# A change to a kernel

A Trainium2 kernel in raw Bass. Each change is traced through the code before it is run; then its result is given, and at the end why.

## The inputs

The reference program's inputs, by name, type and shape:

~~~text
x: float32 [1024, 512]
src: int32 [17408]
dst: int32 [17408]
L0_gnn_W_rel1: float32 [512, 512]
L0_gnn_b_rel1: float32 [512]
L0_gnn_W_root1: float32 [512, 512]
L0_gnn_W_lin1: float32 [512, 512]
L0_gnn_b_lin1: float32 [512]
L0_gnn_W_rel2: float32 [512, 512]
L0_gnn_b_rel2: float32 [512]
L0_gnn_W_root2: float32 [512, 512]
L0_gnn_W_lin2: float32 [512, 512]
L0_gnn_b_lin2: float32 [512]
L0_mix_ln1_s: float32 [2, 512]
L0_mix_ln1_b: float32 [2, 512]
L0_mix_Wq: float32 [2, 512, 512]
L0_mix_bq: float32 [2, 512]
L0_mix_Wk: float32 [2, 512, 512]
L0_mix_bk: float32 [2, 512]
L0_mix_Wv: float32 [2, 512, 512]
L0_mix_bv: float32 [2, 512]
L0_mix_Wo: float32 [2, 512, 512]
L0_mix_bo: float32 [2, 512]
L0_mix_proj: float32 [2, 256, 64]
L0_mix_ln2_s: float32 [2, 512]
L0_mix_ln2_b: float32 [2, 512]
L0_mix_W1: float32 [2, 512, 2048]
L0_mix_b1: float32 [2, 2048]
L0_mix_W2: float32 [2, 2048, 512]
L0_mix_b2: float32 [2, 512]
L0_ffn_router_w: float32 [512, 8]
L0_ffn_w1: float32 [8, 512, 32]
L0_ffn_b1: float32 [8, 32]
L0_ffn_w2: float32 [8, 32, 512]
L0_ffn_b2: float32 [8, 512]
L0_ffn_gamma: float32 [8, 512]
L0_ffn_beta: float32 [8, 512]
~~~

## The kernel

This version passes the check below. Parts that the changes do not touch are left out, as marked.

~~~python
import concourse.bass as bass
from concourse import mybir
from contextlib import ExitStack
N, D, P = 1024, 512, 128
NT, KT = N // P, D // P
H = 2
NH, DH, M = 8, 64, 256
MT = M // P
E_TOT = 2 * 8192 + 1024
EC = E_TOT // P
EXP, EF = 8, 32
FC = 4
LAYERS = 2
EPS_LN, EPS_MOE, EPS_K = 1e-5, 1e-6, 1e-4
DN = float(DH) ** -0.25
SLOTS, PIECES = 4, 2
MIX_SLOTS = 4 + 2 * FC
GNN_SLOTS = 4
N_SLOTS = LAYERS * MIX_SLOTS + LAYERS * GNN_SLOTS
BANKS = 4
f32, f32r = mybir.dt.float32, mybir.dt.float32r
bf16, f16, i32, u32 = mybir.dt.bfloat16, mybir.dt.float16, mybir.dt.int32, mybir.dt.uint32
RMAX = bass.bass_isa.ReduceOp.max
ALU, ACT, AX = mybir.AluOpType, mybir.ActivationFunctionType, mybir.AxisListType
def numbered(names):
    return {name: i for i, name in enumerate(names)}
STEPS = NH // 2 * (NT // 2)
MIX_A = numbered(
# ... lines 29 to 49 left out
def ring_v_attention():
    for what, g in attention_order():
        if what == "ddk":
            yield from (("ddk", g, s, j) for s in range(NT // 2) for j in range(2))
        elif what != "ddq":
            yield from ((what, g, j) for j in range(2))
FFN_ORDER = [("f", 0), ("f", 1), ("g", 0), ("f", 2), ("g", 1), ("f", 3), ("g", 2), ("g", 3)]
MIX_V = numbered(
# ... lines 58 to 63 left out
)
NA, NV = len(MIX_A), len(MIX_V)
assert NA % BANKS == 0 and NV % BANKS == 0
MIX_SPLIT = numbered([n for n in MIX_A if n[0] in ("n1", "o", "n2", "f")])
NS = len(MIX_SPLIT)
MIX_W = numbered(["q", "k", "v", "o"] + [w for w in FFN_ORDER])
GNN_A = numbered([(w, h, m) for w in ("g", "l") for h in range(H) for m in range(KT)])
GNN_V = numbered([("p", t) for t in range(NT)])
def build(nc, x, ends_c, wstream, cols, rows, projt, gcols, b1col, small, w2, ident_c, headmask_c,
          repl_c, iota_c, iota8_c, out):
    ctx = ExitStack()
    with ctx:
        sem = lambda name: ctx.enter_context(nc.semaphore(name))
        sb = lambda name, shape, dt=f32: ctx.enter_context(nc.sbuf_tensor(name, shape, dt))
        ident = sb("ident", [P, P])
        iota8 = sb("iota8", [P, EXP])
        repl = sb("repl", [EXP, 2 * P])
        headmask = sb("headmask", [P, 2])
        proj_sb = sb("proj_sb", [P, M])
# ... lines 83 to 91 left out
        nhalf = sb("nhalf", [P, 2 * NT])
        kmax = sb("kmax", [P, NH // 2, 2, NT // 2])
        kmax1 = sb("kmax1", [P, NH // 2, 2])
        kall = sb("kall", [P, NH // 2, 2])
        nkall = sb("nkall", [P, NH // 2, 2])
        kbias = sb("kbias", [P, NH // 2, 2, NT])
        qmax = sb("qmax", [P, STEPS, 2, 2])
        qbias = sb("qbias", [P, STEPS, 2, 2])
        rden = sb("rden", [P, STEPS, 2, 2])
        KB = 1024
        offs, top = {}, nc.sbuf_base
        for name, size in [("slots", 64 * KB), ("stage", 8 * KB), ("xm", 16 * KB), ("ht", 32 * KB), ("q", 16 * KB),
                           ("k", 16 * KB), ("v", 16 * KB + 256), ("nat", 16 * KB), ("work", 8 * KB), ("rows", 6 * KB)]:
            offs[name] = top
            top += size
        arena = sb("arena", [P, (top - offs["slots"]) // 4])
        at = lambda name, shape, dt, region, skip=0: nc.alloc_sbuf_tensor_at(name, shape, dt, offset=offs[region] + skip)
        Whi = at("w_hi", [P, SLOTS, KT, 512], f32r, "slots")
        Wlo = at("w_lo", [P, SLOTS, KT, 512], f32r, "slots", 32 * KB)
        stage = at("stage", [P, 2, 1024], f32, "stage")
        Xm = at("xm", [P, NT, D], f32, "xm")
        hT = at("ht_hi", [P, KT, N], f32r, "ht"), at("ht_lo", [P, KT, N], f32r, "ht", 16 * KB)
        qT = at("q_t", [P, KT, N], f32, "q")
        kT = at("k_t", [P, KT, N], f32, "k")
        V = at("v_sb", [P, NT, NH // 2, 2 * (DH + 1)], f32, "v")
        nat = at("nat", [P, NT, D], f32, "nat")
        sq = at("sq", [P, 2, 512], f32, "nat")
        expk = at("expk", [P, 2, NT, M], f32, "nat")
        work = at("work", [P, 4, 512], f32, "work")
        rows_sb = at("rows_sb", [P, 3, D], f32, "rows")
        fT = [(at("f0_hi", [P, KT, N], f32r, "q"), at("f0_lo", [P, KT, N], f32r, "k")),
              (at("f1_hi", [P, KT, N], f32r, "v"), at("f1_lo", [P, KT, N], f32r, "v", 16 * KB))]
        xg = at("xg", [P, NT, D], f32, "q")
        AT = at("adj_t", [P, NT, N], f32r, "q")
        Pr = at("p_hi", [P, NT, D], f32r, "v"), at("p_lo", [P, NT, D], f32r, "v", 16 * KB)
        ends_i = at("ends_i", [P, 2, EC], i32, "rows")
        ends_f = at("ends_f", [P, 2, EC], f32, "rows", 2 * EC * 4)
        hot_src = at("hot_src", [P, 2, N], bf16, "v")
        hot_dst = at("hot_dst", [P, 2, P], bf16, "v", 4 * KB)
        iota = at("iota", [P, N], f16, "v", 5 * KB)
        zeros = at("zeros", [P, P], bf16, "v", 7 * KB)
        adj_nat = at("adj_nat", [P, 2, 512], f32, "v", 8 * KB)
        hsum = at("hsum", [P, KT, N], f32, "q")
        Xf = at("xf", [P, NT, D], f32, "k")
        h1 = at("h1", [P, 2, N], f32, "q")
        small_sb = at("small_sb", [EXP, 3, D], f32, "q", 8 * KB)
        hm = [at(f"hm{k}", [P, 2, N], f32, "v", 8 * KB * k) for k in range(2)]
        hotT = [at(f"hot_t{k}", [EXP, N], f32, "v", 16 * KB + 256 + 4 * KB * k) for k in range(3)]
        w2_sb = at("w2_sb", [P, 2, D], f32, "v", 28 * KB + 256)
        zz = [at(f"z{k}", [P, NT, D], f32, "ht", 16 * KB * k) for k in range(2)]
        logit = at("logit", [P, NT, EXP], f32, "work")
        best = at("best", [P, NT, 8], f32, "work", 256)
# ... lines 144 to 150 left out
        psA = ctx.enter_context(nc.psum_tensor("ps_a", [P, BANKS, 512], f32))
        psV = ctx.enter_context(nc.psum_tensor("ps_v", [P, BANKS, 512], f32))
        a_full, a_empty = sem("a_full"), sem("a_empty")
        v_full, v_empty = sem("v_full"), sem("v_empty")
        consts_in, x_in, par_in, ends_in = (sem(s) for s in
            ("consts_in", "x_in", "par_in", "ends_in"))
# ... lines 157 to 160 left out
        normed = sem("normed")
        var_ready, eps_added, rstd_ready = sem("var_ready"), sem("eps_added"), sem("rstd_ready")
        kmax_ready, kall_ready, kbias_ready = sem("kmax_ready"), sem("kall_ready"), sem("kbias_ready")
        expk_done, expk_eps = sem("expk_done"), sem("expk_eps")
        qbias_ready = sem("qbias_ready")
        bias_added = sem("bias_added")
        v_chain = sem("v_chain")
        p_chain = sem("p_chain")
        hot_ready, hot_used = sem("hot_ready"), sem("hot_used")
        adj_full, adj_copied, adj_turned, adj_done = (sem(s) for s in
            ("adj_full", "adj_copied", "adj_turned", "adj_done"))
        gate_in, gate_exp = sem("gate_in"), sem("gate_exp")
        hots_ready, y_ready, stored = sem("hots_ready"), sem("y_ready"), sem("stored")
        rows_in, moe_in = sem("rows_in"), sem("moe_in")
        w_high, high, p_high = sem("w_high"), sem("high"), sem("p_high")
        held = sem("held")
        stats_done, x_normed, nkall_done = sem("stats_done"), sem("x_normed"), sem("nkall_done")
        qmax_done, rden_done, ends_done = sem("qmax_done"), sem("rden_done"), sem("ends_done")
        A_BASE, V_BASE, S_BASE = LAYERS * NA, LAYERS * NV, LAYERS * NS
        GA_T = A_BASE
        GA = GA_T + H * KT
        MA_T = GA + LAYERS * 16
        MA_H = MA_T + H * KT
        GV = V_BASE
        GV_X = GV + LAYERS * NT
        MV_L = GV_X + NT
        MV_O = MV_L + 1
        MV_R = MV_O + 6
        MV_Z = MV_R + 8
        MV_G = MV_Z + 2 * NT
        SP_T = S_BASE
        SP_G = SP_T + H * KT
        SP_M = SP_G + LAYERS * 16
        NORM_X, NORM_MIX = 0, 2 * NT
        NORM_G = LAYERS * NORM_MIX
        NORM_M = NORM_G + NT
        LN_MIX, LN_G, LN_M, LN_Y = 2, 2 + 4 * LAYERS, 4 + 4 * LAYERS, 6 + 4 * LAYERS
        W_GNN = LAYERS * MIX_SLOTS
        def free(i):
            return i + 1
        def done(i):
            return i + (1 + BANKS)
        def hold(engine):
            engine.sem_inc(held, 1)
        def nodes(t):
            return slice(t * P, (t + 1) * P)
        def half(h):
            return slice(h * 512, (h + 1) * 512)
        block = ctx.enter_context(nc.Block())
        @block.sync
        def _(sp):
            sp.dma_start(ident[:], ident_c).then_inc(consts_in, 16)
            sp.dma_start(headmask[:], headmask_c).then_inc(consts_in, 16)
            sp.dma_start(gcol_sb[:], gcols).then_inc(consts_in, 16)
            sp.dma_start(b1_sb[:], b1col).then_inc(consts_in, 16)
            sp.dma_start(iota8[:], iota8_c).then_inc(consts_in, 16)
            sp.dma_start(repl[:], repl_c).then_inc(consts_in, 16)
            for j in range(PIECES):
                sp.dma_start(stage[:, j, :], wstream[0, j]).then_inc(w_in[j], 16)
            with sp.Fori(1, N_SLOTS) as s:
                for j in range(PIECES):
                    sp.wait_ge(w_split, s * PIECES + (j - 1))
                    sp.dma_start(stage[:, j, :], wstream[s, j]).then_inc(w_in[j], 16)
            for t in range(NT):
                sp.wait_ge(v_empty, done(MV_G + 2 * NT + t))
                sp.dma_start(out[t * P:(t + 1) * P, :], Xm[:, t, :]).then_inc(stored, 16)
            sp.wait_ge(stored, 16 * NT)
        @block.tensor
        def _(pe):
            def mm3(ps, left, right, first, last):
                nc.tensor.matmul(ps, left[0], right[0], start=first, stop=False)
                nc.tensor.matmul(ps, left[0], right[1], start=False, stop=False)
                return nc.tensor.matmul(ps, left[1], right[0], start=False, stop=last)
            def part(tensors, k, columns):
                return tensors[0][:, k, columns], tensors[1][:, k, columns]
            def weight(slot, k, columns=slice(0, 512)):
                return Whi[:, slot, k, columns], Wlo[:, slot, k, columns]
            def bank_a(i, base=0):
                pe.wait_ge(a_empty, base + free(i))
                return psA[:, i % BANKS, :]
            def bank_v(i, base=0):
                pe.wait_ge(v_empty, base + free(i))
                return psV[:, i % BANKS, :]
            def turn(ps, sources, full):
                for n, source in enumerate(sources):
                    last = nc.tensor.transpose(ps[:, nodes(n)], source, ident[:])
                last.then_inc(full, 1)
            def into_t(w, right, m, h, ps):
                for k in range(KT):
                    last = mm3(ps, w(k, nodes(m)), part(right, k, half(h)), k == 0, k == KT - 1)
                return last
            def into_nat(w, left, t, ps):
                for k in range(KT):
                    last = mm3(ps, part(left, k, nodes(t)), w(k), k == 0, k == KT - 1)
                return last
            def slot_of(n):
                return lambda k, columns=slice(0, 512): weight(n, k, columns)
            pe.wait_ge(consts_in, 96)
            def mix_layer(L):
                a0, v0, s0 = L * NA, L * NV, L * NS
                def bank(ring, name):
                    return bank_a(MIX_A[name], a0) if ring == "a" else bank_v(MIX_V[name], v0)
                def written_a(name):
                    pe.wait_ge(a_empty, a0 + done(MIX_A[name]))
                def written_v(name):
                    pe.wait_ge(v_empty, v0 + done(MIX_V[name]))
                def weight_slot(name):
                    pe.wait_ge(w_split, L * (MIX_SLOTS * PIECES) + (MIX_W[name] + 1) * PIECES)
                    return slot_of(MIX_W[name] % SLOTS)
                def need_split(name):
                    pe.wait_ge(split, s0 + done(MIX_SPLIT[name]))
                def turn_normed(which):
                    for h in range(H):
                        pe.wait_ge(normed, L * NORM_MIX + (NT * (which - 1) + 4 * (h + 1)))
                        for k in range(KT):
                            turn(bank("a", (f"n{which}", h, k)), [nat[:, 4 * h + n, nodes(k)] for n in range(4)], a_full)
                turn_normed(1)
                def diag(w, m, h):
                    i = w * 8 + m * H + h
                    ps = bank("v", ("diag", w, m, h))
                    pe.wait_ge(sq_ready, L * 16 + (i + 1))
                    for n in range(4):
                        last = nc.tensor.matmul(ps[:, 2 * n:2 * n + 2], sq[:, i % 2, nodes(n)], headmask[:],
                                                start=True, stop=True)
                    last.then_inc(v_full, 1)
# ... lines 286 to 297 left out
                def scores(source, pair, s, banks, full):
                    for n in range(2):
                        for j in range(2):
                            head = slice(DH * j, DH * (j + 1))
                            last = nc.tensor.matmul(banks[j][:, M * n:M * (n + 1)],
                                                    source[head, pair, nodes(2 * s + n)], proj_sb[head, :],
                                                    start=True, stop=True)
                            if n == 1:
                                last.then_inc(full, 1)
                def ddk(pair):
                    for s in range(NT // 2):
                        scores(kT, pair, s, [bank("v", ("ddk", pair, s, j)) for j in range(2)], v_full)
# ... lines 310 to 350 left out
                for t in range(NT):
                    need_split(("o", t // 4, KT - 1))
                    into_nat(slot, hT, t, bank("v", ("wo", t))).then_inc(v_full, 1)
                turn_normed(2)
                for kind, c in FFN_ORDER:
                    slot = weight_slot((kind, c))
                    if kind == "f":
                        for m in range(KT):
                            for h in range(H):
                                need_split(("n2", h, KT - 1))
                                into_t(slot, hT, m, h, bank("a", ("f", c, m, h))).then_inc(a_full, 1)
                    else:
                        need_split(("f", c, KT - 1, H - 1))
                        for t in range(NT):
                            into_nat(slot, fT[c % 2], t, bank("v", ("g", c, t))).then_inc(v_full, 1)
            with pe.Fori(0, LAYERS) as L:
                mix_layer(L)
            for h in range(H):
                pe.wait_ge(normed, NORM_G + 4 * (h + 1))
                for k in range(KT):
                    turn(bank_a(GA_T + h * KT + k), [xg[:, 4 * h + n, nodes(k)] for n in range(4)], a_full)
            pe.wait_ge(v_empty, done(V_BASE - 1))
            with pe.Fori(0, NT) as g:
                pe.wait_ge(hot_ready, g * EC + 1)
                pe.wait_ge(adj_copied, g + 1)
                for s in range(2):
                    nc.tensor.matmul(psV[:, s, :], zeros[:], iota[:, half(s)], start=True, stop=False)
                with pe.Fori(0, EC // 2) as c:
                    for u in range(2):
                        pe.wait_ge(hot_ready, g * EC + c * 2 + (u + 1))
                        for s in range(2):
                            last = nc.tensor.matmul(psV[:, s, :], hot_dst[:, u, :], hot_src[:, u, half(s)],
                                                    start=False, stop=False)
                        last.then_inc(hot_used, 1)
                for s in range(2):
                    last = nc.tensor.matmul(psV[:, s, :], zeros[:], iota[:, half(s)], start=False, stop=True)
                last.then_inc(adj_full, 1)
                pe.wait_ge(adj_copied, g + 2)
                pe.wait_ge(adj_done, g * 2 + 2)
                for s in range(2):
                    turn(psV[:, 2 + s, :], [adj_nat[:, s, nodes(n)] for n in range(4)], adj_turned)
            pe.wait_ge(adj_done, 2 * NT + 2)
            with pe.Fori(0, LAYERS) as L:
                w0 = L * (GNN_SLOTS * PIECES)
                pe.wait_ge(w_split, w0 + (W_GNN + 1) * PIECES)
                pe.wait_ge(split, L * 16 + done(SP_G - 1))
                for t in range(NT):
                    into_nat(slot_of(0), hT, t, bank_v(GV + t, L * NT)).then_inc(v_full, 1)
                pe.wait_ge(w_split, w0 + (W_GNN + 2) * PIECES)
                for h in range(H):
                    for m in range(KT):
                        ps = bank_a(GA + h * KT + m, L * 16)
                        for k in range(KT):
                            mm3(ps, weight(1, k, nodes(m)), part(hT, k, half(h)), k == 0, False)
                        pe.wait_ge(v_empty, L * NT + done(GV + NT - 1))
                        for t in range(NT):
                            for i in range(2):
                                last = nc.tensor.matmul(ps, Pr[i][:, t, nodes(m)], AT[:, t, half(h)],
                                                        start=False, stop=t == NT - 1 and i == 1)
                        last.then_inc(a_full, 1)
                pe.wait_ge(w_split, w0 + (W_GNN + 3) * PIECES)
                for h in range(H):
                    pe.wait_ge(split, L * 16 + done(SP_G + KT * (h + 1) - 1))
                    for m in range(KT):
                        into_t(slot_of(2), hT, m, h, bank_a(GA + 8 + h * KT + m, L * 16)).then_inc(a_full, 1)
            pe.wait_ge(y_ready, KT)
            for t in range(NT):
                turn(bank_v(GV_X + t), [hsum[:, k, nodes(t)] for k in range(KT)], v_full)
            for h in range(H):
# ... lines 420 to 433 left out
            for m in range(2):
                for h in range(H):
                    ps = bank_a(MA_H + 2 * m + h)
                    for k in range(KT):
                        last = mm3(ps, part(w1, k, nodes(m)), part(hT, k, half(h)), k == 0, k == KT - 1)
                    last.then_inc(a_full, 1)
            pe.wait_ge(hots_ready, 1)
            for q in range(3):
# ... lines 442 to 466 left out
        def _(act):
# ... lines 468 to 470 left out
            def evacuate(i, n, base_a, base_s, func, own_wait=False, **how):
                act.wait_ge(a_full, base_a + (i + 1))
                act.wait_ge(split, base_s + free(n))
                if own_wait:
                    hold(act)
                nc.scalar.activation(work[:, n % 4, :], psA[:, i % BANKS, :], func, **how).then_inc(a_empty, 1)
            def mix_layer(L):
# ... lines 478 to 485 left out
                def out(name, func, **how):
                    evacuate(MIX_A[name], MIX_SPLIT[name], a0, s0, func, **how)
                def column(n):
                    return col_sb[:, n:n + 1]
# ... lines 490 to 505 left out
                def exp_k(pair, first, last):
                    act.wait_ge(kbias_ready, L * (NH // 2) + (pair + 1))
                    for n in range(first, last):
                        j, t = divmod(n, NT)
                        nc.scalar.activation(expk[:, j, t, :], expk[:, j, t, :], ACT.Exp, scale=DN,
                                             bias=kbias[:, pair, j, t:t + 1]).then_inc(expk_done, 1)
                exp_k(0, 0, 2 * NT)
                for g in range(STEPS):
                    pair, s = divmod(g, NT // 2)
                    for j in range(2):
                        i = MIX_A[("ddq", g, j)]
                        act.wait_ge(qbias_ready, L * 2 * STEPS + (2 * g + j + 1))
                        if g:
                            act.wait_ge(v_full, v0 + (MIX_V[("tr", g - 1, j)] + 1))
                        for n in range(2):
                            last = nc.scalar.activation(work[:, j, M * n:M * (n + 1)],
# ... lines 522 to 537 left out
                mix_layer(L)
            def gbias(L, n):
                return gcol_sb[:, bass.ds(L * 8 + n, 1)]
            act.wait_ge(v_empty, done(V_BASE - 1))
            act.wait_ge(bias_added, LAYERS * 2 * NT + 1)
            for t in range(NT):
                act.dma_start(nat[:, t, :], x[t * P:(t + 1) * P, :]).then_inc(x_in, 16)
            act.dma_start(ends_i[:], ends_c).then_inc(ends_in, 16)
            act.dma_start(iota[:], iota_c.partition_broadcast(P)).then_inc(ends_in, 16)
            for n in range(H * KT):
                evacuate(GA_T + n, SP_T + n, 0, 0, ACT.Copy)
            with act.Fori(0, LAYERS) as L:
                for n in range(H * KT):
                    evacuate(GA + n, SP_G + n, L * 16, L * 16, ACT.Identity, True, bias=gbias(L, n % KT))
                for n in range(H * KT):
                    evacuate(GA + 8 + n, SP_G + 8 + n, L * 16, L * 16, ACT.Relu, True, bias=gbias(L, 4 + n % KT))
            act.wait_ge(v_full, MV_L)
            act.dma_start(small_sb[:], small).then_inc(moe_in, 16)
            act.dma_start(w2_sb[:], w2).then_inc(moe_in, 16)
            for n in range(H * KT):
                evacuate(MA_T + n, SP_M + n, 0, 0, ACT.Copy)
            for m in range(2):
                for h in range(H):
                    i = MA_H + 2 * m + h
                    act.wait_ge(a_full, i + 1)
                    nc.scalar.activation(h1[:, m, half(h)], psA[:, i % BANKS, :], ACT.Relu,
                                         bias=b1_sb[:, m:m + 1]).then_inc(a_empty, 1)
            act.wait_ge(gate_in, 1)
            nc.scalar.activation(gate[:, 1, :], gate[:, 0, :], ACT.Exp).then_inc(gate_exp, 1)
        @block.gpsimd
        def _(pool):
            pool.sem_inc(bias_added, 1)
            nc.gpsimd.memset(nhalf[:], -0.5).then_inc(p_chain, 1)
            pool.wait_ge(p_chain, 1)
            def split_weight(s, slot):
                for j in range(PIECES):
                    whole = slice(2 * j, 2 * j + 2)
                    hi, lo = (w[:, slot, whole, :].rearrange("p a b -> p (a b)") for w in (Whi, Wlo))
                    pool.wait_ge(w_in[j], s * 16 + 16)
                    hold(pool)
                    nc.gpsimd.tensor_copy(hi, stage[:, j, :]).then_inc(w_high, 1)
                    pool.wait_ge(w_high, s * PIECES + (j + 1))
                    nc.gpsimd.tensor_tensor(lo, stage[:, j, :], hi.bitcast(f32), ALU.subtract).then_inc(w_split, 1)
            def inverse_deviation(base, n, columns, eps=EPS_LN):
                pool.wait_ge(var_ready, base + (n + 1))
                hold(pool)
                nc.gpsimd.tensor_scalar(vare[:, columns], mv[:, columns, 1], eps, None, ALU.add).then_inc(eps_added, 1)
                pool.wait_ge(eps_added, base + (n + 1))
                nc.gpsimd.tensor_tensor(rstd[:, columns], vare[:, columns], nhalf[:, columns], ALU.pow).then_inc(rstd_ready, 1)
            def both_halves(base, n, eps=EPS_LN):
                for h in range(H):
                    inverse_deviation(base, n + h, slice(4 * h, 4 * h + 4), eps)
# ... lines 590 to 593 left out
            def mix_layer(L):
                a0, v0 = L * NA, L * NV
                w_base = L * MIX_SLOTS
                def load(n, last_user):
                    ring, name = last_user
                    if ring == "a":
                        pool.wait_ge(a_full, a0 + (MIX_A[name] + 1))
                    else:
                        pool.wait_ge(v_full, v0 + (MIX_V[name] + 1))
                    split_weight(w_base + n, n % SLOTS)
                def add_row(r, ready):
                    pool.wait_ge(rows_in, L * 16 + 16)
                    pool.wait_ge(normed, L * NORM_MIX + ready)
                    for t in range(NT):
                        nc.gpsimd.tensor_tensor(Xm[:, t, :], Xm[:, t, :], rows_sb[:, r, :], ALU.add).then_inc(bias_added, 1)
                both_halves(L * 4, LN_MIX)
                add_row(1, NT)
                for pair in range(NH // 2):
                    pool.wait_ge(kmax_ready, L * (NH // 2) + (pair + 1))
                    hold(pool)
                    nc.gpsimd.partition_all_reduce(kall[:, pair, :], kmax1[:, pair, :], P, RMAX).then_inc(kall_ready, 1)
                    for j in range(2):
                        pool.wait_ge(expk_done, L * NH * NT + (2 * pair + j + 1) * NT)
                        hold(pool)
                        e = expk[:, j, :, :].rearrange("p t m -> p (t m)")
                        nc.gpsimd.tensor_scalar(e, e, EPS_K, None, ALU.add).then_inc(expk_eps, 1)
                    if pair < 3:
                        load(4 + pair, (("a", ("q", KT - 1, H - 1)), ("a", ("k", KT - 1, H - 1)), ("v", ("v", NT - 1)))[pair])
# ... lines 622 to 624 left out
                for n in range(8, 16):
                    kind, c = FFN_ORDER[n - 8]
                    load(n, ("a", ("f", c, KT - 1, H - 1)) if kind == "f" else ("v", ("g", c, NT - 1)))
            with pool.Fori(0, LAYERS) as L:
                mix_layer(L)
            both_halves(0, LN_G)
            for t in range(NT):
                pool.wait_ge(normed, NORM_G + NT)
                nc.gpsimd.tensor_tensor(Xm[:, t, :], Xm[:, t, :], nat[:, t, :], ALU.add).then_inc(bias_added, 1)
            pool.wait_ge(v_full, GV + NT)
            split_weight(W_GNN + 4, 0)
            pool.wait_ge(a_full, GA + 8)
            split_weight(W_GNN + 5, 1)
            pool.wait_ge(a_full, GA + 16)
            split_weight(W_GNN + 6, 2)
            split_weight(W_GNN + 7, 3)
            both_halves(0, LN_M)
            for q in range(2):
                inverse_deviation(0, LN_Y + q, slice(NT * q, NT * (q + 1)), EPS_MOE)
        @block.vector
        def _(dve):
            dve.sem_inc(v_empty, BANKS)
            dve.sem_inc(split, BANKS)
            def statistics(source, columns):
                for t in columns:
                    last = nc.vector.bn_stats(stats[:, t % NT, :], source(t))
                last.then_inc(stats_done, 1)
            def aggregate(columns, count):
                dve.wait_ge(stats_done, count)
                hold(dve)
                for t in columns:
                    last = nc.vector.bn_aggr(mv[:, t, :], stats[:, t % NT, :])
                last.then_inc(var_ready, 1)
            def normalise(source, dest, sem_, base=0, n=0):
                for h in range(H):
                    tiles = range(4 * h, 4 * h + 4)
                    statistics(source, tiles)
                    aggregate(tiles, base + (n + h + 1))
                for h in range(H):
                    dve.wait_ge(rstd_ready, base + (n + h + 1))
                    for t in range(4 * h, 4 * h + 4):
                        last = nc.vector.tensor_scalar(dest[:, t, :], source(t), mv[:, t, 0:1], rstd[:, t:t + 1],
# ... lines 667 to 669 left out
                return last
            def split_block(n, base, hi, lo, after=None):
                dve.wait_ge(a_empty, after)
                nc.vector.tensor_copy(hi, work[:, n % 4, :]).then_inc(high, 1)
                dve.wait_ge(high, base + (n + 1))
                nc.vector.tensor_tensor(lo, work[:, n % 4, :], hi.bitcast(f32), ALU.subtract).then_inc(split, 1)
# ... lines 676 to 678 left out
            def mix_layer(L):
                a0, v0, s0 = L * NA, L * NV, L * NS
                def job(*name):
                    i = MIX_V[name]
                    dve.wait_ge(v_full, v0 + (i + 1))
                    return psV[:, i % BANKS, :]
                def split_t(name, tensors, k, h):
                    split_block(MIX_SPLIT[name], s0, tensors[0][:, k, half(h)], tensors[1][:, k, half(h)],
                                after=a0 + done(MIX_A[name]))
# ... lines 688 to 699 left out
                def ddk(pair):
                    for s in range(NT // 2):
                        for j in range(2):
                            ps = job("ddk", pair, s, j)
                            nc.vector.tensor_scalar(expk[:, j, 2 * s:2 * s + 2, :],
                                                    ps.rearrange("p (t m) -> p t m", m=M), 1.0, -3.0e38, ALU.mult, ALU.max,
                                                    accum_out=kmax[:, pair, j, s:s + 1]).then_inc(v_empty, 1)
                    dve.wait_ge(v_empty, v0 + done(MIX_V[("ddk", pair, NT // 2 - 1, 1)]))
                    nc.vector.tensor_reduce(kmax1[:, pair, :], kmax[:, pair, :, :], axis=AX.X,
                                            op=ALU.max).then_inc(kmax_ready, 1)
                def k_bias(pair):
                    dve.wait_ge(kall_ready, L * (NH // 2) + (pair + 1))
                    nc.vector.tensor_scalar(nkall[:, pair, :], kall[:, pair, :], -DN, None, ALU.mult).then_inc(nkall_done, 1)
                    dve.wait_ge(nkall_done, L * (NH // 2) + (pair + 1))
                    for j in range(2):
                        last = nc.vector.tensor_scalar(kbias[:, pair, j, :], ndiag[:, 1, :, 2 * pair + j],
                                                       nkall[:, pair, j:j + 1], None, ALU.add)
                    last.then_inc(kbias_ready, 1)
# ... lines 718 to 725 left out
                for what, g in attention_order():
# ... lines 727 to 730 left out
                    for j in range(2):
# ... lines 732 to 749 left out
                        else:
# ... lines 751 to 753 left out
                            nc.vector.tensor_tensor(V[:, 2 * s:2 * s + 2, pair, 1 + DH * j:1 + DH * (j + 1)], ps[:, :, 1 - j:1 - j + DH],
                                                    rden[:, g, j, :].unsqueeze(2).to_broadcast([P, 2, DH]),
                                                    ALU.mult).then_inc(v_empty, 1)
                    if what == "ddq" and s == 0 and pair + 1 < NH // 2:
                        k_bias(pair + 1)
# ... lines 759 to 761 left out
                def onto_residual(name, t):
                    ps = job(*name)
                    nc.vector.tensor_tensor(Xm[:, t, :], ps, Xm[:, t, :], ALU.add).then_inc(v_empty, 1)
                dve.wait_ge(bias_added, L * 2 * NT + (NT + 1))
                for t in range(NT):
# ... lines 767 to 782 left out
                            onto_residual(("g", c, t), t)
            with dve.Fori(0, LAYERS) as L:
                mix_layer(L)
            dve.wait_ge(x_in, 2 * 16 * NT)
            dve.wait_ge(v_empty, done(V_BASE - 1))
            normalise(lambda t: nat[:, t, :], xg, normed, 0, LN_G)
            for n in range(H * KT):
                h, k = divmod(n, KT)
                split_block(SP_T + n, 0, hT[0][:, k, half(h)], hT[1][:, k, half(h)], after=done(GA_T + n))
            dve.wait_ge(ends_in, 32)
            nc.vector.tensor_copy(ends_f[:], ends_i[:]).then_inc(ends_done, 1)
            nc.vector.memset(zeros[:], 0.0).then_inc(ends_done, 1)
            dve.wait_ge(ends_done, 2)
            dve.sem_inc(hot_used, 2)
            dve.sem_inc(adj_copied, 1)
            dve.sem_inc(adj_done, 2)
            with dve.Fori(0, NT) as g:
                with dve.Fori(0, EC // 2) as c:
                    for u in range(2):
                        dve.wait_ge(hot_used, g * EC + c * 2 + (u + 1))
                        edge = c * 2 + u
                        nc.vector.tensor_scalar(hot_dst[:, u, :], iota[:, bass.ts(g, P)], ends_f[:, 1, bass.ds(edge, 1)],
                                                None, ALU.is_equal)
                        nc.vector.tensor_scalar(hot_src[:, u, :], iota[:], ends_f[:, 0, bass.ds(edge, 1)],
                                                None, ALU.is_equal).then_inc(hot_ready, 1)
                dve.wait_ge(adj_full, g + 1)
                nc.vector.tensor_copy(adj_nat[:], psV[:, 0:2, :]).then_inc(adj_copied, 1)
                for s in range(2):
                    dve.wait_ge(adj_turned, g * 2 + (s + 1))
                    nc.vector.tensor_copy(AT[:, 4 * s:4 * s + 4, bass.ts(g, P)],
                                          psV[:, 2 + s, :].rearrange("p (a b) -> p a b", b=P)).then_inc(adj_done, 1)
            dve.wait_ge(bias_added, LAYERS * 2 * NT + NT + 1)
            with dve.Fori(0, LAYERS) as L:
                for t in range(NT):
                    i = GV + t
                    dve.wait_ge(v_full, L * NT + (i + 1))
                    nc.vector.tensor_copy(Pr[0][:, t, :], psV[:, i % BANKS, :]).then_inc(p_high, 1)
                    dve.wait_ge(p_high, L * NT + (t + 1))
                    nc.vector.tensor_tensor(Pr[1][:, t, :], psV[:, i % BANKS, :], Pr[0][:, t, :].bitcast(f32),
                                            ALU.subtract).then_inc(v_empty, 1)
                for n in range(2 * H * KT):
                    stage_, h, m = n // 8, n // KT % H, n % KT
                    dve.wait_ge(a_full, L * 16 + (GA + 8 * stage_ + KT * h + KT))
                    split_block(SP_G + n, L * 16, hT[0][:, m, half(h)], hT[1][:, m, half(h)],
                                after=L * 16 + done(GA + n))
            dve.wait_ge(split, done(SP_M - 1))
            for k in range(KT):
                nc.vector.tensor_tensor(hsum[:, k, :], hT[0][:, k, :].bitcast(f32), hT[1][:, k, :].bitcast(f32),
                                        ALU.add).then_inc(y_ready, 1)
            for t in range(NT):
                i = GV_X + t
                dve.wait_ge(v_full, i + 1)
                nc.vector.tensor_tensor(Xm[:, t, :], psV[:, i % BANKS, :], Xm[:, t, :], ALU.add).then_inc(v_empty, 1)
            dve.wait_ge(v_empty, done(MV_L - 1))
            normalise(lambda t: Xm[:, t, :], Xf, normed, 0, LN_M)
            for n in range(H * KT):
                h, k = divmod(n, KT)
                split_block(SP_M + n, 0, hT[0][:, k, half(h)], hT[1][:, k, half(h)], after=done(MA_T + n))
            steps = [0]
            def then(instruction):
                steps[0] += 1
                instruction.then_inc(v_chain, 1)
                dve.wait_ge(v_chain, steps[0])
            dve.wait_ge(v_full, MV_L + 1)
            dve.wait_ge(split, done(SP_M + 7))
            nc.vector.tensor_copy(logit[:], psV[:, MV_L % BANKS, 0:NT * EXP].rearrange("p (t e) -> p t e", e=EXP)).then_inc(v_empty, 1)
            dve.wait_ge(v_empty, done(MV_L))
            for t in range(NT):
                last = nc.vector.max(best[:, t, :], logit[:, t, :])
            then(last)
            for t in range(NT):
                last = nc.vector.max_index(besti[:, t, :], best[:, t, :], logit[:, t, :])
            then(last)
            nc.vector.tensor_tensor(gate[:, 0, :], best[:, :, 1], best[:, :, 0], ALU.subtract).then_inc(gate_in, 1)
            then(nc.vector.tensor_copy(bestf[:], besti[:]))
            for q in range(2):
# ... lines 859 to 870 left out
            for q in range(3):
                for h in range(H):
                    i = MV_O + 2 * q + h
                    dve.wait_ge(v_full, i + 1)
                    nc.vector.tensor_copy(hotT[q][:, half(h)], psV[0:EXP, i % BANKS, :]).then_inc(v_empty, 1)
            dve.wait_ge(a_empty, done(MA_H + 3))
            for q in range(2):
                for m in range(2):
                    for h in range(H):
                        i = MV_R + 4 * q + 2 * m + h
                        dve.wait_ge(v_full, i + 1)
                        nc.vector.tensor_tensor(hm[q][:, m, half(h)], psV[:, i % BANKS, :], h1[:, m, half(h)],
                                                ALU.mult).then_inc(v_empty, 1)
            for q in range(2):
                for t in range(NT):
# ... lines 886 to 907 left out
def kernel(**inputs):
# ... lines 909 to 915 left out
    def slot(w):
        return w.reshape(PIECES, 2, P, 512).transpose(0, 2, 1, 3).reshape(PIECES, P, 1024)
    def columns(v):
        return v.reshape(-1, P).T
# ... lines 920 to 932 left out
    data = {
# ... lines 934 to 939 left out
        "projt": np.stack([np.concatenate([m("proj")[l].T] * 2) for l in range(LAYERS)]),
        "gcols": np.concatenate([columns(g(n)) for n in ("b_rel1", "b_lin1", "b_rel2", "b_lin2")], axis=1),
        "b1col": columns(e("b1").reshape(-1)),
        "small": np.stack([e(n) for n in ("b2", "gamma", "beta")], axis=1),
        "w2": e("w2").reshape(2, P, D).transpose(1, 0, 2),
        "ident_c": np.eye(P, dtype=np.float32),
        "headmask_c": (np.arange(P)[:, None] // DH == np.arange(2)).astype(np.float32),
        "repl_c": (hidden // EF == np.arange(EXP)[:, None]).astype(np.float32),
        "iota_c": np.arange(N, dtype=np.float16),
        "iota8_c": np.tile(np.arange(EXP, dtype=np.float32), (P, 1)),
    }
    nc = bacc.Bacc("TRN2", target_bir_lowering=False, num_devices=1)
    data = {n: np.ascontiguousarray(v) for n, v in data.items()}
    aps = {n: nc.dram_tensor(n, v.shape, mybir.dt.from_np(v.dtype), kind="ExternalInput").ap() for n, v in data.items()}
    out = nc.dram_tensor("out", (N, D), f32, kind="ExternalOutput").ap()
    build(nc, out=out, **aps)
    r = run_bass_kernel_spmd(nc, [data], core_ids=[0])
    return r.results[0]["out"]
~~~

## The check

Each version is built for the chip and then run in the instruction-level simulator with its race detector on. The run must end, and the outputs must be finite and agree with the reference within bounds. A version can fail by a data race, a semaphore race, a deadlock, NaN or inf, wrong values, a read of memory that it has not written, or a refusal by the build. The simulator fills memory that was never written with NaN and refuses most reads of bytes that still belong to an earlier tile.

## Change 1, to the kernel above

~~~diff
--- before.py
+++ after.py
@@ -8,6 +8,7 @@
 MT = M // P
 E_TOT = 2 * 8192 + 1024
 EC = E_TOT // P
+EP = EC // 2
 EXP, EF = 8, 32
 FC = 4
 LAYERS = 2
@@ -70,7 +71,7 @@
 GNN_A = numbered([(w, h, m) for w in ("g", "l") for h in range(H) for m in range(KT)])
 GNN_V = numbered([("p", t) for t in range(NT)])
 def build(nc, x, ends_c, wstream, cols, rows, projt, gcols, b1col, small, w2, ident_c, headmask_c,
-          repl_c, iota_c, iota8_c, out):
+          repl_c, iota_c, pair_c, iota8_c, out):
     ctx = ExitStack()
     with ctx:
         sem = lambda name: ctx.enter_context(nc.semaphore(name))
@@ -98,12 +99,21 @@
         qmax = sb("qmax", [P, STEPS, 2, 2])
         qbias = sb("qbias", [P, STEPS, 2, 2])
         rden = sb("rden", [P, STEPS, 2, 2])
+        span_p = sb("span_p", [P, 2, NT])
+        span = sb("span", [P, 2, NT])
+        bound = sb("bound", [P, 5, NT])
+        bound_i = sb("bound_i", [P, 5, NT], i32)
+        most_b = sb("most_b", [P, NT])
+        most_p = sb("most_p", [P, 1])
+        most = sb("most", [P, 1])
+        most_i = sb("most_i", [P, 1], i32)
         KB = 1024
-        offs, top = {}, nc.sbuf_base
+        offs, top = {}, (nc.sbuf_base + 31) // 32 * 32
         for name, size in [("slots", 64 * KB), ("stage", 8 * KB), ("xm", 16 * KB), ("ht", 32 * KB), ("q", 16 * KB),
                            ("k", 16 * KB), ("v", 16 * KB + 256), ("nat", 16 * KB), ("work", 8 * KB), ("rows", 6 * KB)]:
             offs[name] = top
             top += size
+        assert top <= nc.sbuf_usable_end
         arena = sb("arena", [P, (top - offs["slots"]) // 4])
         at = lambda name, shape, dt, region, skip=0: nc.alloc_sbuf_tensor_at(name, shape, dt, offset=offs[region] + skip)
         Whi = at("w_hi", [P, SLOTS, KT, 512], f32r, "slots")
@@ -122,7 +132,7 @@
         fT = [(at("f0_hi", [P, KT, N], f32r, "q"), at("f0_lo", [P, KT, N], f32r, "k")),
               (at("f1_hi", [P, KT, N], f32r, "v"), at("f1_lo", [P, KT, N], f32r, "v", 16 * KB))]
         xg = at("xg", [P, NT, D], f32, "q")
-        AT = at("adj_t", [P, NT, N], f32r, "q")
+        adj = at("adj", [P, NT, N], f32, "q")
         Pr = at("p_hi", [P, NT, D], f32r, "v"), at("p_lo", [P, NT, D], f32r, "v", 16 * KB)
         ends_i = at("ends_i", [P, 2, EC], i32, "rows")
         ends_f = at("ends_f", [P, 2, EC], f32, "rows", 2 * EC * 4)
@@ -131,6 +141,10 @@
         iota = at("iota", [P, N], f16, "v", 5 * KB)
         zeros = at("zeros", [P, P], bf16, "v", 7 * KB)
         adj_nat = at("adj_nat", [P, 2, 512], f32, "v", 8 * KB)
+        spans = at("spans", [P, 2, NT, EC], f32, "v", 7 * KB + 256)
+        block_i = at("block_i", [P, EC], i32, "rows", 4 * EC * 4)
+        block_f = at("block_f", [P, EC], f32, "rows", 5 * EC * 4)
+        pair_no = at("pair_no", [P, 2, EC], f32, "rows", 6 * EC * 4)
         hsum = at("hsum", [P, KT, N], f32, "q")
         Xf = at("xf", [P, NT, D], f32, "k")
         h1 = at("h1", [P, 2, N], f32, "q")
@@ -167,6 +181,8 @@
         v_chain = sem("v_chain")
         p_chain = sem("p_chain")
         hot_ready, hot_used = sem("hot_ready"), sem("hot_used")
+        span_ready, span_all, bounds_ready = sem("span_ready"), sem("span_all"), sem("bounds_ready")
+        most_ready, most_all, most_loaded = sem("most_ready"), sem("most_all"), sem("most_loaded")
         adj_full, adj_copied, adj_turned, adj_done = (sem(s) for s in
             ("adj_full", "adj_copied", "adj_turned", "adj_done"))
         gate_in, gate_exp = sem("gate_in"), sem("gate_exp")
@@ -206,6 +222,9 @@
             return slice(t * P, (t + 1) * P)
         def half(h):
             return slice(h * 512, (h + 1) * 512)
+        def pair_bounds(engine, g):
+            load = lambda n, least, most: engine.value_load(bound_i[0:1, n, bass.ds(g, 1)], min_val=least, max_val=most)
+            return load(0, 0, EP - 1), load(1, 1, EP), load(4, 0, (NT + 1) * EP)
         block = ctx.enter_context(nc.Block())
         @block.sync
         def _(sp):
@@ -370,14 +389,15 @@
                 for k in range(KT):
                     turn(bank_a(GA_T + h * KT + k), [xg[:, 4 * h + n, nodes(k)] for n in range(4)], a_full)
             pe.wait_ge(v_empty, done(V_BASE - 1))
+            pe.wait_ge(bounds_ready, 1)
             with pe.Fori(0, NT) as g:
-                pe.wait_ge(hot_ready, g * EC + 1)
+                first, end, base = pair_bounds(pe, g)
                 pe.wait_ge(adj_copied, g + 1)
                 for s in range(2):
                     nc.tensor.matmul(psV[:, s, :], zeros[:], iota[:, half(s)], start=True, stop=False)
-                with pe.Fori(0, EC // 2) as c:
+                with pe.Fori(first, end) as c:
                     for u in range(2):
-                        pe.wait_ge(hot_ready, g * EC + c * 2 + (u + 1))
+                        pe.wait_ge(hot_ready, (c + base) * 2 + (u + 1))
                         for s in range(2):
                             last = nc.tensor.matmul(psV[:, s, :], hot_dst[:, u, :], hot_src[:, u, half(s)],
                                                     start=False, stop=False)
@@ -390,6 +410,8 @@
                 for s in range(2):
                     turn(psV[:, 2 + s, :], [adj_nat[:, s, nodes(n)] for n in range(4)], adj_turned)
             pe.wait_ge(adj_done, 2 * NT + 2)
+            pe.wait_ge(most_loaded, 1)
+            largest = pe.value_load(most_i[0:1, 0:1], min_val=0, max_val=E_TOT)
             with pe.Fori(0, LAYERS) as L:
                 w0 = L * (GNN_SLOTS * PIECES)
                 pe.wait_ge(w_split, w0 + (W_GNN + 1) * PIECES)
@@ -400,14 +422,21 @@
                 for h in range(H):
                     for m in range(KT):
                         ps = bank_a(GA + h * KT + m, L * 16)
-                        for k in range(KT):
+                        for k in range(KT - 1):
                             mm3(ps, weight(1, k, nodes(m)), part(hT, k, half(h)), k == 0, False)
                         pe.wait_ge(v_empty, L * NT + done(GV + NT - 1))
-                        for t in range(NT):
-                            for i in range(2):
-                                last = nc.tensor.matmul(ps, Pr[i][:, t, nodes(m)], AT[:, t, half(h)],
-                                                        start=False, stop=t == NT - 1 and i == 1)
-                        last.then_inc(a_full, 1)
+                        with pe.If(largest <= 4096):
+                            for t in range(NT):
+                                for i in range(2):
+                                    nc.tensor.matmul(ps, Pr[i][:, t, nodes(m)], adj[:, t, half(h)].bitcast(f32r),
+                                                     start=False, stop=False)
+                        with pe.Else():
+                            for t in range(NT):
+                                for i in range(2):
+                                    nc.tensor.matmul(ps, Pr[i][:, t, nodes(m)].bitcast(f32), adj[:, t, half(h)],
+                                                     start=False, stop=False)
+                        mm3(ps, weight(1, KT - 1, nodes(m)), part(hT, KT - 1, half(h)), False,
+                            True).then_inc(a_full, 1)
                 pe.wait_ge(w_split, w0 + (W_GNN + 3) * PIECES)
                 for h in range(H):
                     pe.wait_ge(split, L * 16 + done(SP_G + KT * (h + 1) - 1))
@@ -544,6 +573,7 @@
                 act.dma_start(nat[:, t, :], x[t * P:(t + 1) * P, :]).then_inc(x_in, 16)
             act.dma_start(ends_i[:], ends_c).then_inc(ends_in, 16)
             act.dma_start(iota[:], iota_c.partition_broadcast(P)).then_inc(ends_in, 16)
+            act.dma_start(pair_no[:], pair_c.partition_broadcast(P)).then_inc(ends_in, 16)
             for n in range(H * KT):
                 evacuate(GA_T + n, SP_T + n, 0, 0, ACT.Copy)
             with act.Fori(0, LAYERS) as L:
@@ -631,6 +661,11 @@
             for t in range(NT):
                 pool.wait_ge(normed, NORM_G + NT)
                 nc.gpsimd.tensor_tensor(Xm[:, t, :], Xm[:, t, :], nat[:, t, :], ALU.add).then_inc(bias_added, 1)
+            pool.wait_ge(span_ready, 1)
+            nc.gpsimd.partition_all_reduce(span[:].rearrange("p a b -> p (a b)"), span_p[:].rearrange("p a b -> p (a b)"),
+                                           P, RMAX).then_inc(span_all, 1)
+            pool.wait_ge(most_ready, 1)
+            nc.gpsimd.partition_all_reduce(most[:], most_p[:], P, RMAX).then_inc(most_all, 1)
             pool.wait_ge(v_full, GV + NT)
             split_weight(W_GNN + 4, 0)
             pool.wait_ge(a_full, GA + 8)
@@ -789,28 +824,61 @@
             for n in range(H * KT):
                 h, k = divmod(n, KT)
                 split_block(SP_T + n, 0, hT[0][:, k, half(h)], hT[1][:, k, half(h)], after=done(GA_T + n))
-            dve.wait_ge(ends_in, 32)
-            nc.vector.tensor_copy(ends_f[:], ends_i[:]).then_inc(ends_done, 1)
-            nc.vector.memset(zeros[:], 0.0).then_inc(ends_done, 1)
-            dve.wait_ge(ends_done, 2)
-            dve.sem_inc(hot_used, 2)
+            steps = [0]
+            def then(instruction):
+                steps[0] += 1
+                instruction.then_inc(v_chain, 1)
+                dve.wait_ge(v_chain, steps[0])
+            dve.wait_ge(ends_in, 48)
+            nc.vector.tensor_copy(ends_f[:], ends_i[:])
+            nc.vector.memset(zeros[:], 0.0)
+            then(nc.vector.tensor_scalar(block_i[:], ends_i[:, 1, :], 7, None, ALU.arith_shift_right))
+            then(nc.vector.tensor_copy(block_f[:], block_i[:]))
+            for r in range(2):
+                for b in range(NT):
+                    last = nc.vector.scalar_tensor_tensor(out=spans[:, r, b, :], in0=block_f[:], scalar=float(b),
+                                                          in1=pair_no[:, r, :], op0=ALU.is_equal, op1=ALU.mult)
+            then(last)
+            nc.vector.tensor_reduce(span_p[:], spans[:], axis=AX.X, op=ALU.max).then_inc(span_ready, 1)
+            dve.wait_ge(span_all, 1)
+            first_, end_, count_, before_, base_ = (bound[:, n, :] for n in range(5))
+            then(nc.vector.tensor_scalar(end_, span[:, 0, :], 1.0, None, ALU.max))
+            then(nc.vector.tensor_scalar(first_, span[:, 1, :], -1.0, float(EP), ALU.mult, ALU.add))
+            then(nc.vector.tensor_scalar(count_, end_, 1.0, None, ALU.subtract))
+            then(nc.vector.tensor_tensor(first_, first_, count_, ALU.min))
+            then(nc.vector.tensor_tensor(count_, end_, first_, ALU.subtract))
+            then(nc.vector.memset(before_[:, 0:1], 0.0))
+            for b in range(NT - 1):
+                then(nc.vector.tensor_tensor(before_[:, b + 1:b + 2], before_[:, b:b + 1], count_[:, b:b + 1], ALU.add))
+            then(nc.vector.tensor_tensor(base_, before_, first_, ALU.subtract))
+            then(nc.vector.tensor_scalar(base_, base_, float(EP), None, ALU.add))
+            then(nc.vector.tensor_copy(bound_i[:], bound[:]))
+            nc.vector.engine_nop().then_inc(bounds_ready, 1)
+            dve.sem_inc(hot_ready, 2 * EP)
+            dve.sem_inc(hot_used, 2 * EP + 2)
             dve.sem_inc(adj_copied, 1)
             dve.sem_inc(adj_done, 2)
             with dve.Fori(0, NT) as g:
-                with dve.Fori(0, EC // 2) as c:
+                first, end, base = pair_bounds(dve, g)
+                with dve.Fori(first, end) as c:
                     for u in range(2):
-                        dve.wait_ge(hot_used, g * EC + c * 2 + (u + 1))
+                        dve.wait_ge(hot_used, (c + base) * 2 + (u + 1))
                         edge = c * 2 + u
                         nc.vector.tensor_scalar(hot_dst[:, u, :], iota[:, bass.ts(g, P)], ends_f[:, 1, bass.ds(edge, 1)],
                                                 None, ALU.is_equal)
                         nc.vector.tensor_scalar(hot_src[:, u, :], iota[:], ends_f[:, 0, bass.ds(edge, 1)],
                                                 None, ALU.is_equal).then_inc(hot_ready, 1)
                 dve.wait_ge(adj_full, g + 1)
-                nc.vector.tensor_copy(adj_nat[:], psV[:, 0:2, :]).then_inc(adj_copied, 1)
+                nc.vector.tensor_scalar(adj_nat[:], psV[:, 0:2, :], 1.0, 0.0, ALU.mult, ALU.max,
+                                        accum_out=most_b[:, bass.ds(g, 1)]).then_inc(adj_copied, 1)
                 for s in range(2):
                     dve.wait_ge(adj_turned, g * 2 + (s + 1))
-                    nc.vector.tensor_copy(AT[:, 4 * s:4 * s + 4, bass.ts(g, P)],
+                    nc.vector.tensor_copy(adj[:, 4 * s:4 * s + 4, bass.ts(g, P)],
                                           psV[:, 2 + s, :].rearrange("p (a b) -> p a b", b=P)).then_inc(adj_done, 1)
+            dve.wait_ge(adj_copied, NT + 1)
+            nc.vector.tensor_reduce(most_p[:], most_b[:], axis=AX.X, op=ALU.max).then_inc(most_ready, 1)
+            dve.wait_ge(most_all, 1)
+            nc.vector.tensor_copy(most_i[:], most[:]).then_inc(most_loaded, 1)
             dve.wait_ge(bias_added, LAYERS * 2 * NT + NT + 1)
             with dve.Fori(0, LAYERS) as L:
                 for t in range(NT):
@@ -838,11 +906,6 @@
             for n in range(H * KT):
                 h, k = divmod(n, KT)
                 split_block(SP_M + n, 0, hT[0][:, k, half(h)], hT[1][:, k, half(h)], after=done(MA_T + n))
-            steps = [0]
-            def then(instruction):
-                steps[0] += 1
-                instruction.then_inc(v_chain, 1)
-                dve.wait_ge(v_chain, steps[0])
             dve.wait_ge(v_full, MV_L + 1)
             dve.wait_ge(split, done(SP_M + 7))
             nc.vector.tensor_copy(logit[:], psV[:, MV_L % BANKS, 0:NT * EXP].rearrange("p (t e) -> p t e", e=EXP)).then_inc(v_empty, 1)
@@ -946,6 +1009,7 @@
         "headmask_c": (np.arange(P)[:, None] // DH == np.arange(2)).astype(np.float32),
         "repl_c": (hidden // EF == np.arange(EXP)[:, None]).astype(np.float32),
         "iota_c": np.arange(N, dtype=np.float16),
+        "pair_c": np.stack([np.arange(EC) // 2 + 1, EP - np.arange(EC) // 2]).astype(np.float32),
         "iota8_c": np.tile(np.arange(EXP, dtype=np.float32), (P, 1)),
     }
     nc = bacc.Bacc("TRN2", target_bir_lowering=False, num_devices=1)
~~~

### Trace

1. Hunks, in the diff's order.
- `EP = EC // 2` = 68 (EC = 136). `build` gains `pair_c`.
- New small tiles `span_p`, `span`, `bound`, `bound_i`, `most_b`, `most_p`, `most`, `most_i`. The arena base is rounded to 32 bytes and an assert is added.
- `AT` (f32r) becomes `adj` (f32), [P, 8, 1024], 32 KiB over regions "q" and "k".
- `spans` in "v"; `block_i`, `block_f`, `pair_no` in "rows".
- Six new semaphores. `pair_bounds` loads rows 0, 1 and 4 of `bound_i`.
- PE adjacency loop: `bounds_ready` replaces the `hot_ready` wait, the bounds come from registers, and `largest` is loaded.
- PE GNN group on `psA`: an `If`/`Else`, with the last `mm3` moved to the end.
- ACT: a third DMA on `ends_in`. Pool: two `partition_all_reduce`.
- DVE: bounds chain, new pre-increments, `accum_out`, `most` chain; `then` moved up; both `ends_done` increments and the wait on them removed.
- Host: `pair_c`, shape [2, 136].

2. Do the new placements collide? In "rows": `ends_i` 0–1088, `ends_f` 1088–2176, `block_i` 2176–2720, `block_f` 2720–3264, `pair_no` 3264–4352, all inside 6144 and disjoint. In "v": `iota` 5120–7168, `zeros` 7168–7424, `spans` 2·8·136·4 = 8704 bytes at 7424–16128. `spans` overlaps `adj_nat` (8192–12288). Its only reader is the `tensor_reduce` that raises `span_ready`. Pool then raises `span_all`, and `dve.wait_ge(span_all, 1)` stands before the first write of `adj_nat`. The earlier PE readers of "v" are covered by `dve.wait_ge(v_empty, done(V_BASE - 1))`. The small tiles add about 500 bytes; the total cannot be formed because lines 83–91 are left out.

3. Is each new name written before it is read? `pair_no` is DMA'd after `act.wait_ge(bias_added, LAYERS * 2 * NT + 1)`, which ends Pool's reads of `rows_sb`. `ends_in` reaches 3·16 = 48, and the wait is on the full 48. `block_i` and `block_f` each sit inside `then`. All 16 slices of `spans` are written before `then(last)`. The rows of `bound`: `end_`, `first_` and `count_` are written whole, `before_` column 0 by memset and columns 1–7 by the loop, then `base_`. `bound_i` copies a fully written tile.

4. Does the removed `ends_done` wait leave `zeros` or `ends_f` open? Neither instruction carries an increment now. The Trainium skill, "PSUM — Partial Sum Buffer", gives VectorE a strict FIFO queue, and the next instruction is waited on through `v_chain`. PE reads `zeros` and `iota` only after `pe.wait_ge(bounds_ready, 1)`. That increment rides on `engine_nop`, which is itself behind the `v_chain` wait for the `bound_i` copy, so PE's `value_load` of `bound_i` is covered as well.

5. Are the bounds right? `span[:, 0, b]` is the largest pair number plus 1 among edges whose destination `>> 7` equals b. `span[:, 1, b]` is 68 minus the smallest, so `first_` is the smallest pair. An empty block gives end = 1 and first = min(68, 0) = 0, one harmless trip. Every pair holding an edge of block b lies in [first, end), whatever the edge order; the layout of `ends_c` is built in lines left out. `base` ranges from 0 − 67 + 68 = 1 to 7·68 + 68 = 544, under `max_val` 612.

6. Do the counts meet? (c + base) = 68 + before + (c − first), so it counts trips from 68.
- First trip: PE waits `hot_ready` 137, 138; the pre-increment is 136, so each needs one real compare. DVE waits `hot_used` 137, 138, met by the pre-increment 138.
- Second trip: DVE waits 139, PE's first release of slot u = 0.
- Block change with 68 trips in g = 0: the last waits are 271, 272 and g = 1 opens at 273, with no gap.
- Last trip with all counts 68: c + base = 67 + 544 = 611, waits 1223, 1224 = 136 + 1088.
PE raises `hot_used` only after `hot_ready` 137, which comes after both `sem_inc` lines on DVE, so each value has one increment that can meet it.

7. Can the `most` chain deadlock or race? `adj_copied` ends at 1 + 8 = 9 = `NT + 1`, and DVE waits on it before reducing `most_b`, whose 8 columns come from g = 0..7. The chain is `most_ready` → Pool → `most_all` → copy → `most_loaded` → PE. Pool reaches `span_ready` after `normed` ≥ `NORM_G + NT`, raised earlier on DVE. Pool's `v_full` wait at `GV + NT` comes after `most_all`, so nothing in the chain needs later PE work. The PSUM source is read by DVE alone between `adj_full` and `adj_copied`, and multiply by 1 leaves counts unchanged.

8. Is the reordered group sound? k = 0 carries `start=True`; k = 1, 2, sixteen adjacency matmuls and k = 3 accumulate in the same bank. `a_full` rides on the final matmul, and matmuls finish in program order, so ACT's evacuation and DVE's overwrite of `hT` still follow all reads. `Pr` is guarded by the unchanged `v_empty` wait ahead of the `If`, and `adj` by `pe.wait_ge(adj_done, 2 * NT + 2)` = 18.

9. Is the `adj` operand legal for its matmul? The writer is `nc.vector.tensor_copy(adj[:, 4 * s:4 * s + 4, bass.ts(g, P)], ...)` with an f32 output. The reader is `adj[:, t, half(h)].bitcast(f32r)` as the moving operand of a float32r matmul. Every other printed float32r operand (`Whi`, `Wlo`, `hT`, `fT`, `Pr`, the old `AT`) is declared f32r and written under that type; the bitcasts in the passing code go only from f32r to f32. The Trainium skill, "DMA: Bandwidth & Descriptors", treats a float32r destination as a cast from float32, so the two are not one format under two names. Here a float32r matmul consumes bytes whose producer did no such cast. The counts are small integers, so the values themselves would survive. The condition `largest <= 4096` is known only at run time, and the build sees both branches with an f32 producer. Whether the build accepts this the Trainium skill does not say. No printed line closes it.

10. Remaining new operands. `arith_shift_right` is i32 to i32. The `Else` matmuls are f32 by f32 with 512 columns, one bank. Pool's reduces touch SBUF only. The register-addressed `accum_out`, three loaded registers inside nested loops on PE and DVE, and `nc.sbuf_usable_end` are further first uses that only the build can judge.

11. Weighing. Ordering, counts, placements and values close in steps 2–8; the riskiest access there, `adj_nat` over `spans`, is closed by `dve.wait_ge(span_all, 1)`. The open point is static and would be met before any simulation on every schedule: an f32-written tensor fed to a float32r matmul (step 9), with the first uses of step 10 pointing to the same stage. The forecast is a refusal by the build; if the build accepts, the run should pass.

Verdict before the run: the build refuses it (chance of passing: 41 in 100).

### Result

The version passed the check.

## Why change 1 passed

A near version read memory that it had not written, or went out of bounds:

~~~text
RuntimeError: Attempt to read data for sbuf tensor adj_r_69 (id: 58) accessed memory that's potentially conflicting with
  - adj_68 (line 118, 
~~~

From that version to this one:

~~~diff
--- before.py
+++ after.py
@@ -134,5 +134,4 @@
         xg = at("xg", [P, NT, D], f32, "q")
         adj = at("adj", [P, NT, N], f32, "q")
-        adj_r = at("adj_r", [P, NT, N], f32r, "q")
         Pr = at("p_hi", [P, NT, D], f32r, "v"), at("p_lo", [P, NT, D], f32r, "v", 16 * KB)
         ends_i = at("ends_i", [P, 2, EC], i32, "rows")
@@ -430,5 +429,5 @@
                             for t in range(NT):
                                 for i in range(2):
-                                    nc.tensor.matmul(ps, Pr[i][:, t, nodes(m)], adj_r[:, t, half(h)],
+                                    nc.tensor.matmul(ps, Pr[i][:, t, nodes(m)], adj[:, t, half(h)].bitcast(f32r),
                                                      start=False, stop=False)
                         with pe.Else():
~~~

The change could most easily have broken where the adjacency matrix is written as f32 and read as f32r. DVE writes it with `nc.vector.tensor_copy(adj[:, 4 * s:4 * s + 4, bass.ts(g, P)], ...)`. The `If` branch on PE reads `adj[:, t, half(h)].bitcast(f32r)`, a view of that same tensor, after `pe.wait_ge(adj_done, 2 * NT + 2)`, which is 18: the pre-increment 2 plus 2 for each of 8 blocks.

The near version declared a second tensor, `adj_r = at("adj_r", [P, NT, N], f32r, "q")`, over the same 32 KiB and read `adj_r[:, t, half(h)]`. Of those two names only `adj` is written in the printed lines. The message names this pair: a read of `adj_r_69` "potentially conflicting with" `adj_68`. The message also shows that the run takes the `If` branch.

The deciding rule comes from the check and the message: bytes belong to the tensor that last wrote them, and most reads under another name are refused, this matmul's among them. A bitcast keeps the name. Other overlays obey this too: `adj_nat` over `spans` is written under its own name before PE turns it.

The build accepted the f32 writer with the f32r reader, and the values agreed. How the chip reads such bytes: not run. The `Else` branch was built but likely not run.

The trace in hindsight. Step 9 went wrong where it took a DMA rule as a ground against the matmul operand: "so the two are not one format under two names". That the producer did no cast is true of the code. Step 9 left open whether the build accepts this, yet step 11 ranked that open point above a pass.

It assumed that a rule for DMA destinations also binds matmul operands. The Trainium skill, "DMA: Bandwidth & Descriptors", says in the same row that a float32r source is read as float32, and the kernel's `hi.bitcast(f32)` shows 4-byte views on one tensor. With steps 2–8 closed, a pass was the better forecast. Step 9 also never noted that the bitcast keeps writer and reader under `adj`.

Step 2 sized the small tiles at about 500 bytes; they add 64+64+160+160+32+4+4+4 = 492, so it stands. Step 4 inferred completion from FIFO order; the pass is the simulator's.

To carry over. When a change writes an SBUF tensor in one dtype and reads it in another of the same size, check that the reader is a bitcast of the written tensor and not a second tensor placed at the same offset. A dtype rule stated for DMA does not by itself forecast a build refusal of a matmul operand.
